# A change to a kernel

A Trainium2 kernel in raw Bass. Each change is traced through the code before it is run; then its result is given, and at the end why.

## The inputs

The reference program's inputs, by name, type and shape:

~~~text
x: float32 [12500, 64]
src: int32 [400000]
dst: int32 [400000]
edge_attr_32: float32 [400000, 32]
L0_gnn_u: float32 [16, 32]
L0_gnn_W1: float32 [192, 64]
L0_gnn_b1: float32 [64]
L0_gnn_W2: float32 [160, 64]
L0_gnn_b2: float32 [64]
L1_gnn_W1: float32 [64, 64]
L1_gnn_b1: float32 [64]
L1_gnn_We1: float32 [32, 64]
L1_gnn_be1: float32 [64]
L1_gnn_bias1: float32 [64]
L1_gnn_W2: float32 [64, 64]
L1_gnn_b2: float32 [64]
L1_gnn_We2: float32 [32, 64]
L1_gnn_be2: float32 [64]
L1_gnn_bias2: float32 [64]
L1_gnn_g1: float32 [64]
L1_gnn_beta1: float32 [64]
L1_gnn_g2: float32 [64]
L1_gnn_beta2: float32 [64]
~~~

## The kernel

This version passes the check below. Parts that the changes do not touch are left out, as marked.

~~~python
import concourse.bass as bass
from concourse import mybir
from contextlib import ExitStack
N, E, P, F, C, G = 12500, 400000, 128, 64, 32, 32
TILES = E // P
S = 5
STEPS = TILES // S
RING = 4
HEAD = 1 + RING
ITERS = (STEPS - HEAD) // RING
assert STEPS == HEAD + ITERS * RING
USES = [len(range(u, STEPS, RING)) for u in range(RING)]
NB = -(-N // P)
NPAD = NB * P
GB = 7
NG = NB // GB
GW = GB * F
REST = N - (NB - 1) * P
PARTS = 3
WIN = PARTS * F // 2
STACK = 3
SPAN = NPAD + P
W0 = F + C
CAT = F + C + 2
ROWS = 125
PER = TILES // ROWS
SCRATCH = 3 * PER * P
EPS = 1e-5
def build(nc, a, out):
    fp32, i32, bf16 = mybir.dt.float32, mybir.dt.int32, mybir.dt.bfloat16
    ALU, ACT, AX = mybir.AluOpType, mybir.ActivationFunctionType, mybir.AxisListType
    ctx = ExitStack()
    with ctx:
        def sb(name, shape, dt=fp32):
            return ctx.enter_context(nc.sbuf_tensor(name, shape, dt))
        def ps(name, shape):
            return ctx.enter_context(nc.psum_tensor(name, shape, fp32))
        def sem(name):
            return ctx.enter_context(nc.semaphore(name))
        def dram(name, shape, dt=fp32):
            return nc.dram_tensor(name, shape, dt).ap()
        source_table = [dram(f"source_table{l}", (NPAD, F)) for l in range(3)]
# ... lines 43 to 47 left out
        along = sb("along", [P, P])
        tri = sb("tri", [P, P])
        ident = sb("ident", [P, P])
        before = sb("before", [P, P])
# ... lines 52 to 68 left out
        first = sb("first", [P, NB + 1])
# ... lines 70 to 100 left out
        tile_rows = xflat[:, 0:2 * GB * P].bitcast(i32).rearrange("p (h q e) -> p h q e", h=2, e=P)
        is_less = xflat[:, 2 * GB * P:3 * GB * P].rearrange("p (q e) -> p q e", e=P)
        xt = sb("xt", [F, 2, GB * P])
        b_rows = sb("b_rows", [P, 2, GB, F])
        index = sb("index", [P, RING, S], i32)
        rows = sb("rows", [P, RING, S, F])
        at = 0
        def part(n, parts=P):
            nonlocal at
            at += n
            return scratch[0:parts, at - n:at]
        eat = part(RING * 2 * P, STACK * C).rearrange("p (u n e) -> p u n e", u=RING, n=2)
# ... lines 113 to 116 left out
        hit = sb("hit", [P, 2, S, P])
        summed_in = sb("summed_in", [P, 2, S, F])
        message = sb("message", [P, RING, S, W0])
        node_idx = sb("node_idx", [P, 2, GB], i32)
        fetched = sb("fetched", [P, 2, GB, W0])
        cat = sb("cat", [P, 2, GB, CAT])
        window_b = window.rearrange("p u s w -> p (u s w)").bitcast(bf16)\
            .rearrange("p (u s w) -> p u s w", u=RING, s=S)
        terms_b = by_rank[:, 0:NB * WIN].bitcast(bf16).rearrange("p (b w) -> p b w", b=NB)
        def within(of, at, n, parts=P):
            return of[:, :, :, :].rearrange("p u s w -> p (u s w)")[0:parts, at:at + n]
        cat_t = sb("cat_t", [CAT, 2, GB * P])
# ... lines 129 to 136 left out
        pre_ps = ps("pre_ps", [P, 2, 512])
        sum_ps = ps("sum_ps", [P, 4, 512])
        turn_ps = sum_ps[:, 2:4, :]
        out_ps = ps("out_ps", [P, 512])
        stat_ps = ps("stat_ps", [P, 512])
        turn = turn_ps.rearrange("p h n -> p (h n)")
        stage = [of[:, 0:GB * W0].rearrange("p (q w) -> p q w", w=W0) for of in
                 (rows.rearrange("p u s f -> p (u s f)"), hit.rearrange("p h s e -> p (h s e)"))]
        pre_wide = pre_ps[:, :, :].rearrange("p h n -> p (h n)")
        weights_in = sem("weights_in")
        firsts_in = sem("firsts_in")
        dst_in = sem("dst_in")
        xt_in = [sem(f"xt_in{h}") for h in range(2)]
        xn_in = sem("xn_in")
        tile_rows_in = [sem(f"tile_rows_in{h}") for h in range(2)]
        b_out = [sem(f"b_out{h}") for h in range(2)]
# ... lines 153 to 181 left out
        places_kept = sem("places_kept")
        cleared = sem("cleared")
        slot = range(RING)
        index_in = {u: sem(f"index_in_{u}") for u in (0, 2)}
        rows_in = [[sem(f"rows_in{l}_{u}") for u in slot] for l in range(3)]
        eat_in = {u: sem(f"eat_in_{u}") for u in (0, 2)}
        ea_in = [sem(f"ea_in_{u}") for u in slot]
        window_in = [sem(f"window_in_{u}") for u in slot]
        place_row_in = [sem(f"place_row_in_{u}") for u in slot]
# ... lines 191 to 193 left out
        pre_done = sem("pre_done")
        added = sem("added")
        message_made = sem("message_made")
# ... lines 197 to 200 left out
        tile_summed = [sem(f"tile_summed{l}") for l in range(3)]
        tile_added = [sem(f"tile_added{l}") for l in range(3)]
# ... lines 203 to 229 left out
        class Count:
            def __init__(self, engine, own):
                self.engine, self.own, self.base, self.n = engine, own, 0, 0
            def note(self, ins):
                ins.then_inc(self.own, 1)
                self.n += 1
            def wait(self):
                self.engine.wait_ge(self.own, self.base + self.n)
            def link(self, ins):
                self.note(ins)
                self.wait()
        def loop(engine, times, body, count=None, per=None):
            start = count.n if count else 0
            body(0, True)
# ... lines 244 to 252 left out
                count.base, count.n = 0, begin + times * per
        class Step:
            def __init__(self, i, j):
                self.i, self.j = i, j
                self.number, self.slot, self.turn = i * RING + j, j % RING, i + j // RING
                self.half = j % 2
                self.pair = self.slot - self.half
            def __add__(self, d):
                return Step(self.i, self.j + d)
            @property
            def opens_pair(self):
                return self.half == 0
            @property
            def both(self):
                return 1 if isinstance(self.number, int) and self.number == STEPS - 1 else 2
            @property
            def real(self):
                return not isinstance(self.number, int) or 0 <= self.number < STEPS
            def loads(self, l, each=16):
                return (self.turn + l * USES[self.slot]) * each + each
            def pair_loads(self, l=0):
                return (self.turn + l * USES[self.pair]) * 16 + 16
        def pipeline(engine, body, lead=0, lag=0):
            for n in range(-lead, HEAD):
                body(Step(0, n))
            tail = -(-lead // RING) or 1
            with engine.Fori(1, ITERS + 1 - tail) as i:
                for j in range(1, RING + 1):
                    body(Step(i, j))
            for n in range(STEPS - tail * RING, STEPS + lag):
                body(Step(0, n))
        def wait(engine, on, value):
            if not isinstance(value, int) or value > 0:
                engine.wait_ge(on, value)
        def column(table, k):
            return table[:, bass.ds(k, 1)]
        def over(row, shape, axis):
            return row.unsqueeze(axis).to_broadcast(shape)
        block = ctx.enter_context(nc.Block())
        def wait_for_table(engine, l):
            if l == 0:
                engine.wait_ge(b_out[1], 16 * NG // 2)
            else:
                engine.wait_ge(table_out[l - 1], 16 * (NG, NG // 2)[l - 1])
        def store_b(sp, g):
            sp.dma_start(source_table[0][g * GB * P:(g + 1) * GB * P, :].rearrange("(b p) f -> p b f", p=P),
                         b_rows[:, g % 2, :, :]).then_inc(b_out[g % 2], 16)
        def turned(g):
            to = (turn, pre_wide)[g % 2]
            return to[:, 0:GB * P].rearrange("p (q w) -> p q w", w=P)
        @block.sync
        def _(sp):
            rank_regs = [ctx.enter_context(sp.register(f"rank{s}")) for s in range(S)]
            sp.dma_start(tile_firsts[:, :], a["first_steps"].rearrange("(q c) -> q c", c=PER)).then_inc(firsts_in, 16)
            loads = [
                (w_ab[:, 0:F], a["L0_gnn_W1"][0:F, :]), (w_ab[:, F:2 * F], a["L0_gnn_W1"][F:2 * F, :]),
                *((w_edge[n * C:(n + 1) * C, n * F:(n + 1) * F], a["L0_gnn_W1"][2 * F:2 * F + C, :]) for n in range(STACK)),
# ... lines 310 to 326 left out
            for to, of in loads:
                sp.dma_start(to, of).then_inc(weights_in, 16)
            assert len(loads) == N_WEIGHTS
            sp.dma_start(dst_i, a["dst_steps"].rearrange("(q c) e -> q (c e)", c=PER)).then_inc(dst_in, 16)
            sp.dma_start(tile_behind[:, :], a["behind_steps"].rearrange("(q c) -> q c", c=PER)).then_inc(dst_in, 16)
            for g in range(NG):
                h = g % 2
                if g >= 2:
                    sp.wait_ge(ab_done, g - 1)
                sp.dma_start(xt[:, h, :], a["x_t"][:, g * GB * P:(g + 1) * GB * P]).then_inc(xt_in[h], 16)
                if g >= 1:
                    sp.wait_ge(ab_kept, g)
                    store_b(sp, g - 1)
            sp.wait_ge(ab_kept, NG)
            store_b(sp, NG - 1)
            def load_index(m):
                sp.dma_start(index[:, m.slot:m.slot + m.both, :], a["src_steps"][bass.ds(m.number, m.both), :, :]
                             .rearrange("k p s -> p k s")).then_inc(index_in[m.slot], 16)
            for n in range(0, RING, 2):
                load_index(Step(0, n))
            sp.wait_ge(places_b_made, 1)
            sp.dma_start(place_rows.rearrange("(q c) e -> q (c e)", c=PER), places_b).then_inc(places_out, 16)
# ... lines 349 to 360 left out
            for h in range(2):
                sp.wait_ge(b_out[h], 16 * NG // 2)
            for l in range(3):
                if l:
                    wait_for_table(sp, l)
                def steps(at, l=l):
                    m = at + 6
                    early = l == 0 and isinstance(m.number, int) and m.number < RING
                    if m.real and m.opens_pair and not early:
                        for u in range(2):
                            wait(sp, rows_in[l][m.slot + u], m.turn * (16 * S))
                        load_index(m)
                    m = at + 5
                    if l == 0 and m.real:
                        wait(sp, pre_done, m.number - RING + 1)
                        sp.reg_load(rank_regs, tile_ranks[:, bass.ds(m.number * S, S)])
                        for s in range(S):
                            r = sp.snap(rank_regs[s], min_val=0, max_val=NPAD)
                            sp.dma_start(window[:, m.slot, s, :], ranked[bass.ds(r, P), :])\
                                .then_inc(window_in[m.slot], 16)
                        wait(sp, spread_made, m.number - RING + 1)
                        sp.dma_start(place_row[:, m.slot, :], place_rows[bass.ds(m.number * S, S), :]
                                     .rearrange("s e -> (s e)").partition_broadcast(P))\
                            .then_inc(place_row_in[m.slot], 16)
                    m = at + 4
                    if l == 0 and m.real and m.opens_pair:
                        wait(sp, pre_done, m.number - RING + 2)
                        sp.dma_start(eat[:, m.slot:m.slot + m.both, :, :],
                                     a["edge_t_steps"][bass.ds(m.number, m.both), :, :, :]
                                     .rearrange("k c n e -> c k n e")).then_inc(eat_in[m.slot], 16)
                    if l == 1 and m.real:
                        wait(sp, tile_summed[l], (m.number - RING + 1) * S)
                        sp.dma_start(message[:, m.slot, :, F:W0], a["edge_steps"][bass.ds(m.number, 1), :, :, :]
                                     .rearrange("k p s c -> (k p) s c")).then_inc(ea_in[m.slot], 16)
                pipeline(sp, steps, lead=6)
                for g in range(NG):
                    sp.wait_ge(rank_kept[l], g + 1)
                    sp.dma_start(sums[l][g * GB * P:(g + 1) * GB * P, :].rearrange("(b p) w -> p b w", p=P),
# ... lines 399 to 426 left out
        def _(pool):
            for m in (tri, ident, before, shift, wrap, ones):
                nc.gpsimd.memset(m[:, :], 0.0 if m in (ident, shift, wrap) else 1.0).then_inc(pool_step, 1)
            nc.gpsimd.memset(unreal[:, :], -1.0).then_inc(pool_step, 1)
            exact = dict(allow_small_or_imprecise_dtypes=True)
            nc.gpsimd.iota(along[:, :], pattern=[[1, P]], base=0, channel_multiplier=0, **exact).then_inc(consts, 1)
            nc.gpsimd.iota(node[:, :], pattern=[[P, NB]], base=0, channel_multiplier=1, **exact).then_inc(consts, 1)
            nc.gpsimd.iota(lane[:, :], pattern=[[1, 1]], base=0, channel_multiplier=1, **exact).then_inc(consts, 1)
            pool.wait_ge(pool_step, 7)
            for m, op, fill, base, ch, st in ((tri, ALU.is_ge, 0.0, 0, 1, -1), (ident, ALU.not_equal, 1.0, 0, 1, -1),
                                              (before, ALU.is_ge, 0.0, -1, -1, 1), (shift, ALU.not_equal, 1.0, -1, 1, -1),
                                              (wrap, ALU.not_equal, 1.0, P - 1, 1, -1),
                                              (unreal, ALU.is_ge, 0.0, -REST, 1, 0)):
                nc.gpsimd.affine_select(out=m[:, :], in_=m[:, :], compare_op=op, fill=fill, base=base,
                                        pattern=[[st, P]], channel_multiplier=ch).then_inc(consts, 1)
            pool.wait_ge(tile_known, 1)
            dst_rows = a["dst_rows"]
            for g in range(NG):
                if g >= 2:
                    pool.wait_ge(rows_compared, g - 1)
                for q in range(GB):
                    b = g * GB + q
                    nc.gpsimd.indirect_dma_start(
                        tile_rows[:, g % 2, q, :], None, dst_rows[:, :],
                        bass.IndirectOffsetOnAxis(ap=tile_of[:, b:b + 1], axis=0)).then_inc(tile_rows_in[g % 2], 16)
            pool.wait_ge(place_known, 1)
            pool.wait_ge(ab_kept, NG)
            pool.wait_ge(term_low, NG)
            for b in range(NB):
                nc.gpsimd.indirect_dma_start(
                    ranked[:, :], bass.IndirectOffsetOnAxis(ap=place[:, b:b + 1], axis=0),
                    terms[:, b, :], None).then_inc(ranked_out, 16)
            for h in range(2):
                pool.wait_ge(b_out[h], 16 * NG // 2)
            for l in range(3):
                def steps(at, l=l):
                    wait(pool, added if l == 0 else tile_summed[l],
                         (at.number - RING + 1) * (1 if l == 0 else S))
                    pool.wait_ge(index_in[at.pair], at.pair_loads(l))
                    pool.nop(nofuse=True)
                    for s in range(S):
                        to = message[:, at.slot, s, 0:F] if l == 1 else rows[:, at.slot, s, :]
                        nc.gpsimd.indirect_dma_start(
                            to, None, source_table[l][:, :],
                            bass.IndirectOffsetOnAxis(ap=index[:, at.slot, s:s + 1], axis=0))\
                            .then_inc(rows_in[l][at.slot], 16)
                pipeline(pool, steps)
                for g in range(NG):
                    h = g % 2
                    if g >= 2:
                        pool.wait_ge(cat_made[l], g - 1)
                    nc.gpsimd.tensor_copy(node_idx[:, h, :], rank_i[:, g * GB:(g + 1) * GB]).then_inc(idx_copied[l], 1)
                    pool.wait_ge(idx_copied[l], g + 1)
                    pool.wait_ge(sums_out[l][h], 16 * (g // 2 + 1))
                    pool.nop(nofuse=True)
                    for q in range(GB):
                        nc.gpsimd.indirect_dma_start(
                            fetched[:, h, q, 0:width[l]], None, sums[l][0:(g + 1) * GB * P, :],
                            bass.IndirectOffsetOnAxis(ap=node_idx[:, h, q:q + 1], axis=0))\
                            .then_inc(fetched_in[l][h], 16)
        @block.tensor
        def _(pe):
# ... lines 489 to 495 left out
            mm(stat_ps[:, 128:128 + NB], before[:, :], t[0][:, :], start=True, stop=True)
            mm(stat_ps[:, 256:256 + NB], ones[:, :], t[0][:, :], start=True, stop=True).then_inc(prefixed, 1)
            pe.wait_ge(weights_in, 16 * N_WEIGHTS)
            pe.wait_ge(globals_ready, 1)
# ... lines 500 to 512 left out
            mm(stat_ps[:, 0:NB], shift[:, :], first[:, 0:NB], start=True, stop=False)
            mm(stat_ps[:, 0:NB], wrap[:, :], first[:, 1:NB + 1], start=False, stop=True).then_inc(last_ps, 1)
            pe.wait_ge(some_known, 1)
            mm(stat_ps[:, 128:128 + NB], before[:, :], some[:, :], start=True, stop=True)
            mm(stat_ps[:, 256:256 + NB], ones[:, :], some[:, :], start=True, stop=True).then_inc(rank_ps, 1)
            pe.wait_ge(moves_known, 1)
            mm(out_ps[0:ROWS, 0:1], tri[0:ROWS, 0:ROWS], moves_upto[:, PER - 1:PER], start=True, stop=True)\
# ... lines 520 to 526 left out
                nc.tensor.transpose(turn_ps[:, c % 2, 0:ROWS], starts[:, c * P:(c + 1) * P], ident[0:ROWS, 0:ROWS])\
                    .then_inc(places_turned, 1)
            def before_relu(m):
                pe.wait_ge(eat_in[m.pair], m.pair_loads())
                wait(pe, added, m.number - 1)
                pe.wait_ge(spread_made, m.number + 1)
                pe.wait_ge(window_in[m.slot], m.loads(0, 16 * S))
                for q in range(0, S, STACK):
                    n = min(STACK, S - q)
                    mm(pre_ps[:, m.half, q * F:(q + n) * F], eat[0:n * C, m.slot, q // STACK, :],
                       w_edge[0:n * C, 0:n * F], start=True, stop=False)
                    for s in range(q, q + n):
                        for c in range(PARTS):
                            one = mm(pre_ps[:, m.half, s * F:(s + 1) * F], spread[:, m.half, s, :],
                                     window_b[:, m.slot, s, c * F:(c + 1) * F], start=False,
                                     stop=(c == PARTS - 1 and s == q + n - 1))
                one.then_inc(pre_done, 1)
            for l in range(3):
                w = width[l]
                def steps(at, l=l, w=w):
                    if l == 0 and (at + 2).real:
                        before_relu(at + 2)
                    if not at.real:
                        return
                    if l == 0:
                        pe.wait_ge(message_made, at.number + 1)
                    else:
                        pe.wait_ge(rows_in[l][at.slot], at.loads(0, 16 * S))
                        if l == 1:
                            pe.wait_ge(ea_in[at.slot], at.loads(0))
                    pe.wait_ge(hit_made[l], at.number + 1)
                    for s in range(S):
                        wait(pe, tile_added[l], at.number * S + (s - 3))
                        mm(sum_ps[0:w, (at.j * S + s) % 4, 0:P], (message if l < 2 else rows)[:, at.slot, s, 0:w],
                           hit[:, at.half, s, :], start=True, stop=True).then_inc(tile_summed[l], 1)
                pipeline(pe, steps, lead=2 if l == 0 else 0)
                pe.wait_ge(tile_added[l], TILES)
                for g in range(NG):
                    if g >= 2:
# ... lines 566 to 596 left out
                def column_sums(g, l, opens=False):
                    pe.wait_ge(node_kept[l], g + 1)
                    mm(stat_ps[:, 0:GW], ones[:, :], conv[:, bass.ds(g * GB, GB), :].rearrange("p q f -> p (q f)"),
                       start=opens, stop=False)
                loop(pe, NG // 2, groups)
                if l:
# ... lines 603 to 606 left out
                    def square_sums(i, peeled, l=l):
                        for h in range(2):
                            pe.wait_ge(squared[l], i * 2 + h + 1)
                            mm(stat_ps[:, 0:GW], ones[:, :], z[:, h, :, :].rearrange("p q f -> p (q f)"),
                               start=(peeled and h == 0), stop=False).then_inc(square_used[l], 1)
                    loop(pe, NG // 2, square_sums)
                    mm(stat_ps[:, (GB - 1) * F:GW], unreal[:, :], z[:, 1, GB - 1, :], start=False, stop=True)\
                        .then_inc(stat_done, 1)
        @block.scalar
        def _(act):
            copy = nc.scalar.copy
            for g in range(NG):
                h = g % 2
                of = (turn, pre_wide)[h][:, 0:GB * P].rearrange("p (q w) -> p q w", w=P)
                act.wait_ge(ab_done, g + 1)
                if g >= 2:
                    act.wait_ge(term_low, g - 1)
                copy(y[:, h, :, :], of[:, :, 0:F])
                copy(terms_b[:, g * GB:(g + 1) * GB, 0:F], of[:, :, 0:F]).then_inc(term_high, 1)
                if g >= 2:
                    act.wait_ge(b_out[h], 16 * (g // 2))
                copy(b_rows[:, h, :, :], of[:, :, F:P]).then_inc(ab_kept, 1)
                act.wait_ge(term_rest, g + 1)
                copy(terms_b[:, g * GB:(g + 1) * GB, F:2 * F], y[:, h, :, :]).then_inc(term_mid, 1)
            for l in range(3):
                w = width[l]
                def steps(at):
                    act.wait_ge(added, at.number + 1)
                    wait(act, tile_summed[0], (at.number - RING + 1) * S)
                    nc.scalar.activation(message[:, at.slot, :, 0:F], summed_in[:, at.half, :, :], ACT.Relu)\
                        .then_inc(message_made, 1)
                if l == 0:
                    pipeline(act, steps)
                for g in range(NG):
                    act.wait_ge(rank_turned[l], g + 1)
                    if g >= 2:
                        act.wait_ge(sums_out[l][g % 2], 16 * (g // 2))
                    copy(stage[g % 2][:, :, 0:w], turned(g)[:, :, 0:w]).then_inc(rank_kept[l], 1)
                def groups(i, peeled, l=l):
                    for h in range(2):
                        g = i * 2 + h
                        act.wait_ge(cat_turned[l], g + 1)
                        if not peeled:
                            act.wait_ge(node_out[l], i * 2 + h - 1)
                        copy(cat_t[:, h, :], turn[0:CAT, 0:GB * P]).then_inc(cat_t_made[l], 1)
                        if l == 0 and not (peeled and h == 0):
                            root(g - 1)
                def root(g):
                    act.wait_ge(var_made, g + 1)
                    nc.scalar.activation(m7[:, 3, :], m7[:, 2, :], ACT.Sqrt, bias=eps[:, :], scale=1.0 / F)\
                        .then_inc(dev_made, 1)
# ... lines 658 to 660 left out
                if l:
                    def squares(i, peeled, l=l):
                        for h in range(2):
                            g = i * 2 + h
                            act.wait_ge(centred[l], g + 1)
                            if not peeled:
                                act.wait_ge(square_used[l], i * 2 + h - 1)
                            nc.scalar.activation(z[:, h, :, :], conv[:, bass.ds(g * GB, GB), :], ACT.Square)\
                                .then_inc(squared[l], 1)
                    loop(act, NG // 2, squares)
                    act.wait_ge(bn_var_made, l)
                    nc.scalar.activation(dev[:, :], var[:, :], ACT.Sqrt, bias=eps[:, :], scale=1.0 / N)\
                        .then_inc(bn_dev_made, 1)
            def last_roots(i, peeled):
                act.wait_ge(last_var_made, i + 1)
                nc.scalar.activation(m14[:, 3, :], m14[:, 2, :], ACT.Sqrt, bias=eps[:, :], scale=1.0 / F)\
                    .then_inc(last_dev_made, 1)
            loop(act, NG // 2, last_roots)
        @block.vector
        def _(dve):
            V = nc.vector
            count = Count(dve, dve_step)
            link = count.link
            def after_norm(src, centre, result, m, n, var_sem, dev_sem, done, g):
                wide = [P, n, F]
                link(V.tensor_reduce(m[:, 0, :], src, AX.X, ALU.add))
                link(V.tensor_scalar(m[:, 1, :], m[:, 0, :], 1.0 / F, None, ALU.mult))
                link(V.tensor_tensor(centre, src, over(m[:, 1, :], wide, 2), ALU.subtract))
                link(V.tensor_tensor(src, centre, centre, ALU.mult))
                V.tensor_reduce(m[:, 2, :], src, AX.X, ALU.add).then_inc(var_sem, 1)
                dve.wait_ge(dev_sem, g + 1)
                link(V.reciprocal(m[:, 4, :], m[:, 3, :]))
                V.tensor_tensor(result, centre, over(m[:, 4, :], wide, 2), ALU.mult).then_inc(done, 1)
            def prefix():
                link(V.tensor_copy(t[1][:, :], stat_ps[:, 256:256 + NB]))
                link(V.tensor_tensor_scan(t[2][:, :], ones[:, 0:NB], t[1][:, :], 0.0, ALU.mult, ALU.add))
                link(V.tensor_tensor(t[3][:, :], t[2][:, :], t[1][:, :], ALU.subtract))
                link(V.tensor_tensor(t[3][:, :], t[3][:, :], stat_ps[:, 128:128 + NB], ALU.add))
# ... lines 699 to 736 left out
            def compare(i, peeled):
                for h in range(2):
# ... lines 739 to 748 left out
                    link(V.tensor_tensor(is_less, tile_rows[:, h, :, :],
                                         over(node[:, bass.ds(g * GB, GB)], [P, GB, P], 2), ALU.is_lt))
                    V.tensor_reduce(t[5][:, bass.ds(g * GB, GB)], is_less, AX.X, ALU.add).then_inc(rows_compared, 1)
            loop(dve, NG // 2, compare, count)
            dve.wait_ge(rows_compared, NG)
# ... lines 754 to 765 left out
            link(V.tensor_tensor(t[5][:, :], t[5][:, :], some[:, :], ALU.mult))
            V.tensor_tensor(place[:, :], t[5][:, :], t[4][:, :], ALU.add).then_inc(place_known, 1)
            dve.wait_ge(row_moves_ps, 1)
            link(V.tensor_copy(row_moves[:, :], out_ps[0:ROWS, 0:1]))
# ... lines 770 to 776 left out
            for l in range(3):
# ... lines 778 to 780 left out
                    dve.wait_ge(places_kept, PER)
                    dve.wait_ge(ranks_in, 16)
                V.memset(by_rank[:, :], 0.0).then_inc(by_rank_cleared, 1)
                def steps(at, l=l, w=w):
                    o, m = at + 3, at + 1
                    if at.real:
                        dve.reg_load(add_regs, tile_ranks[:, bass.ds(at.number * S, S)])
                    if l == 0 and o.real:
                        dve.wait_ge(place_row_in[o.slot], o.loads(0))
                        wait(dve, pre_done, o.number - 1)
                        V.tensor_scalar(spread[:, o.half, :, :].rearrange("p s e -> p (s e)"), place_row[:, o.slot, :],
                                        lane[:, 0:1], None, ALU.is_equal).then_inc(spread_made, 1)
                    if l == 0 and m.real:
                        dve.wait_ge(pre_done, m.number + 1)
                        dve.wait_ge(rows_in[0][m.slot], m.loads(0, 16 * S))
                        wait(dve, message_made, m.number - 1)
                        V.tensor_tensor(summed_in[:, m.half, :, :].rearrange("p s f -> p (s f)"),
                                        pre_ps[:, m.half, 0:S * F],
                                        rows[:, m.slot, :, :].rearrange("p s f -> p (s f)"), ALU.add)\
                            .then_inc(added, 1)
                    if m.real:
                        wait(dve, tile_summed[l], (m.number - 1) * S)
                        V.tensor_tensor(hit[:, m.half, :, :], over(along[:, :], [P, S, P], 1),
                                        over(edge_place[:, bass.ds(m.number * S, S)], [P, S, P], 2), ALU.is_equal)\
                            .then_inc(hit_made[l], 1)
                    if at.real:
                        for s in range(S):
                            r = dve.snap(add_regs[s], min_val=0, max_val=NPAD)
                            at_rank = by_rank[0:w, bass.ds(r, P)]
                            dve.wait_ge(tile_summed[l], at.number * S + s + 1)
                            if isinstance(at.number, int) and at.number == 0 and s == 0:
                                dve.wait_ge(by_rank_cleared, l + 1)
                            else:
                                dve.wait_ge(tile_added[l], at.number * S + s)
                            V.tensor_tensor(at_rank, at_rank, sum_ps[0:w, (at.j * S + s) % 4, 0:P], ALU.add)\
                                .then_inc(tile_added[l], 1)
                pipeline(dve, steps, lead=3 if l == 0 else 1)
                def inputs_of(i, h, l):
                    g = i * 2 + h
                    blocks = bass.ds(g * GB, GB)
                    dve.wait_ge(fetched_in[l][h], i * (16 * GB) + 16 * GB)
                    mask = some[:, blocks]
                    if l == 0:
                        V.tensor_tensor(cat[:, h, :, 0:F], fetched[:, h, :, 0:F], over(mask, [P, GB, F], 2),
                                        ALU.mult).then_inc(cat_made[l], 1)
                    else:
                        if l == 1:
                            link(V.tensor_tensor(edge_cat[:, blocks, 0:C], fetched[:, h, :, F:W0],
                                                 over(mask, [P, GB, C], 2), ALU.mult))
                        count.note(V.tensor_tensor(cat[:, h, :, 0:F], fetched[:, h, :, 0:F],
                                                   over(mask, [P, GB, F], 2), ALU.mult))
                        V.tensor_copy(cat[:, h, :, F:CAT], edge_cat[:, blocks, :])
                        count.wait()
                        V.tensor_tensor(cat[:, h, :, 0:F], cat[:, h, :, 0:F], (xn if l == 1 else conv)[:, blocks, :],
                                        ALU.add).then_inc(cat_made[l], 1)
                def outputs_of(i, h, l):
                    g = i * 2 + h
# ... lines 838 to 869 left out
                    def centre(i, peeled, l=l):
                        for h in range(2):
                            some_blocks = conv[:, bass.ds((i * 2 + h) * GB, GB), :]
                            V.tensor_tensor(some_blocks, some_blocks, over(mean[:, :], [P, GB, F], 1), ALU.subtract)\
                                .then_inc(centred[l], 1)
# ... lines 875 to 881 left out
                    def scale(i, peeled):
                        pair = conv[:, bass.ds(i * 2 * GB, 2 * GB), :]
                        link(V.tensor_tensor(pair, pair, over(gain[:, :], [P, 2 * GB, F], 1), ALU.mult))
                        V.tensor_tensor(pair, pair, over(rows_b[:, 2, :], [P, 2 * GB, F], 1), ALU.add)\
                            .then_inc(conv_ready, 1)
                    loop(dve, NG // 2, scale, count)
            def result(i, peeled):
                pair = bass.ds(i * 2 * GB, 2 * GB)
                yy, zz = (v[:, :, :, :].rearrange("p h q f -> p (h q) f") for v in (y, z))
                link(V.tensor_tensor(yy, conv[:, pair, :], over(gain[:, :], [P, 2 * GB, F], 1), ALU.mult))
                link(V.tensor_tensor(yy, yy, over(rows_b[:, 5, :], [P, 2 * GB, F], 1), ALU.add))
                link(V.tensor_tensor(yy, yy, xn[:, pair, :], ALU.add))
                after_norm(yy, zz, conv[:, pair, :], m14, 2 * GB, last_var_made, last_dev_made, final_made, i)
            loop(dve, NG // 2, result, count)
N_CONSTS = 9
N_WEIGHTS = 28
def kernel(**inputs):
# ... lines 899 to 910 left out
    tiles = ea.reshape(TILES, P, C)[::-1].reshape(STEPS, S, P, C)
    arrays["edge_steps"] = np.ascontiguousarray(tiles.transpose(0, 2, 1, 3))
# ... lines 913 to 916 left out
    handles = {n: nc.dram_tensor(f"in_{n}", v.shape, mybir.dt.from_np(v.dtype), kind="ExternalInput").ap()
               for n, v in arrays.items()}
    out = nc.dram_tensor("out", (N, F), mybir.dt.float32, kind="ExternalOutput").ap()
# ... lines 920 to 923 left out
~~~

## The check

Each version is built for the chip and then run in the instruction-level simulator with its race detector on. The run must end, and the outputs must be finite and agree with the reference within bounds. A version can fail by a data race, a semaphore race, a deadlock, NaN or inf, wrong values, a read of memory that it has not written, or a refusal by the build. The simulator fills memory that was never written with NaN and refuses most reads of bytes that still belong to an earlier tile.

## Change 1, to the kernel above

~~~diff
--- before.py
+++ after.py
@@ -5,11 +5,16 @@
 TILES = E // P
 S = 5
 STEPS = TILES // S
-RING = 4
-HEAD = 1 + RING
-ITERS = (STEPS - HEAD) // RING
-assert STEPS == HEAD + ITERS * RING
-USES = [len(range(u, STEPS, RING)) for u in range(RING)]
+RING = 5
+CYCLE = 30
+CYCLES = -(-STEPS // CYCLE)
+USES = len(range(0, STEPS, RING))
+FAR = STEPS // CYCLE
+FAR_TILES = (2, 5, 5)
+FAR_BY_SP = (0, 14, 14)
+CHUNK = 4
+CHUNKS = P // CHUNK
+TURNS = CYCLE // RING
 NB = -(-N // P)
 NPAD = NB * P
 GB = 7
@@ -101,8 +106,9 @@
         tile_rows = xflat[:, 0:2 * GB * P].bitcast(i32).rearrange("p (h q e) -> p h q e", h=2, e=P)
         is_less = xflat[:, 2 * GB * P:3 * GB * P].rearrange("p (q e) -> p q e", e=P)
         xt = sb("xt", [F, 2, GB * P])
+        far_index = xt[0:1, 0, 0:S * P].bitcast(i32)
         b_rows = sb("b_rows", [P, 2, GB, F])
-        index = sb("index", [P, RING, S], i32)
+        index = sb("index", [P, CYCLE, S], i32)
         rows = sb("rows", [P, RING, S, F])
         at = 0
         def part(n, parts=P):
@@ -119,6 +125,7 @@
         message = sb("message", [P, RING, S, W0])
         node_idx = sb("node_idx", [P, 2, GB], i32)
         fetched = sb("fetched", [P, 2, GB, W0])
+        far = fetched.rearrange("p h q w -> p (h q w)")[:, 0:S * W0].rearrange("p (s w) -> p s w", w=W0)
         cat = sb("cat", [P, 2, GB, CAT])
         window_b = window.rearrange("p u s w -> p (u s w)").bitcast(bf16)\
             .rearrange("p (u s w) -> p u s w", u=RING, s=S)
@@ -143,6 +150,8 @@
         stage = [of[:, 0:GB * W0].rearrange("p (q w) -> p q w", w=W0) for of in
                  (rows.rearrange("p u s f -> p (u s f)"), hit.rearrange("p h s e -> p (h s e)"))]
         pre_wide = pre_ps[:, :, :].rearrange("p h n -> p (h n)")
+        along_ps = out_ps[:, 0:P]
+        tile_sum = [sum_ps[:, s, 0:P] for s in range(4)] + [stat_ps[:, 0:P]]
         weights_in = sem("weights_in")
         firsts_in = sem("firsts_in")
         dst_in = sem("dst_in")
@@ -182,9 +191,13 @@
         places_kept = sem("places_kept")
         cleared = sem("cleared")
         slot = range(RING)
-        index_in = {u: sem(f"index_in_{u}") for u in (0, 2)}
-        rows_in = [[sem(f"rows_in{l}_{u}") for u in slot] for l in range(3)]
-        eat_in = {u: sem(f"eat_in_{u}") for u in (0, 2)}
+        index_in = [sem(f"index_in_{t}") for t in range(TURNS)]
+        rows_in = [sem(f"rows_in_{u}") for u in slot]
+        far_index_in = sem("far_index_in")
+        far_by_sp = sem("far_by_sp")
+        far_by_act = sem("far_by_act")
+        far_by_pool = sem("far_by_pool")
+        eat_in = [sem(f"eat_in_{u}") for u in slot]
         ea_in = [sem(f"ea_in_{u}") for u in slot]
         window_in = [sem(f"window_in_{u}") for u in slot]
         place_row_in = [sem(f"place_row_in_{u}") for u in slot]
@@ -253,34 +266,66 @@
                 count.base, count.n = 0, begin + times * per
         class Step:
             def __init__(self, i, j):
+                i, j = i + j // CYCLE, j % CYCLE
                 self.i, self.j = i, j
-                self.number, self.slot, self.turn = i * RING + j, j % RING, i + j // RING
-                self.half = j % 2
-                self.pair = self.slot - self.half
+                self.number, self.slot, self.half = i * CYCLE + j, j % RING, j % 2
+                self.turn = i * TURNS + j // RING
+                self.far = j == CYCLE - 1 and not (isinstance(i, int) and i >= FAR)
             def __add__(self, d):
                 return Step(self.i, self.j + d)
             @property
-            def opens_pair(self):
-                return self.half == 0
-            @property
-            def both(self):
-                return 1 if isinstance(self.number, int) and self.number == STEPS - 1 else 2
-            @property
             def real(self):
                 return not isinstance(self.number, int) or 0 <= self.number < STEPS
-            def loads(self, l, each=16):
-                return (self.turn + l * USES[self.slot]) * each + each
-            def pair_loads(self, l=0):
-                return (self.turn + l * USES[self.pair]) * 16 + 16
-        def pipeline(engine, body, lead=0, lag=0):
-            for n in range(-lead, HEAD):
+            def loads(self):
+                return self.turn * 16 + 16
+            def row_loads(self, l):
+                turn = self.turn if self.slot < RING - 1 else self.i * (TURNS - 1) + self.j // RING
+                return (turn + l * (USES if self.slot < RING - 1 else USES - FAR)) * (16 * S) + 16 * S
+            def index_loads(self, l):
+                t = self.j // RING
+                return (self.i + l * len(range(t, USES, TURNS))) * 16 + 16
+            def far_loads(self, n, before):
+                return self.i * (16 * n) + 16 * (before + n)
+        def pipeline(engine, body, lead=0):
+            for n in range(-lead, CYCLE):
                 body(Step(0, n))
-            tail = -(-lead // RING) or 1
-            with engine.Fori(1, ITERS + 1 - tail) as i:
-                for j in range(1, RING + 1):
+            with engine.Fori(1, CYCLES - 2) as i:
+                for j in range(CYCLE):
                     body(Step(i, j))
-            for n in range(STEPS - tail * RING, STEPS + lag):
+            for n in range((CYCLES - 2) * CYCLE, STEPS):
                 body(Step(0, n))
+        def load_far_rows(engine, regs, at, l, chunks, landed):
+            first, end = chunks
+            n, tiles = end - first, FAR_TILES[l]
+            if not at.real or isinstance(at.i, int) and at.i >= FAR:
+                return
+            for k in range(n):
+                if 1 + k * (CYCLE - 5) // n == at.j:
+                    if k == 0:
+                        engine.wait_ge(far_index_in, at.i * 16 + (16 * FAR * l + 16))
+                        engine.nop(nofuse=True)
+                    p0 = (first + k) * CHUNK
+                    engine.reg_load(regs, far_index[:, p0 * S:(p0 + CHUNK) * S])
+                    for p in range(CHUNK):
+                        for tile in range(tiles):
+                            r = engine.snap(regs[p * S + tile], min_val=0, max_val=N - 1)
+                            engine.dma_start(far[p0 + p:p0 + p + 1, tile, 0:F], source_table[l][bass.ds(r, 1), :])\
+                                .then_inc(landed, 16)
+        def far_before(l, of):
+            return FAR * sum(of(k) for k in range(l))
+        def far_sp_rows(l):
+            return FAR_BY_SP[l] * CHUNK * FAR_TILES[l]
+        def far_act_rows(l):
+            return FAR_TILES[l] * P - far_sp_rows(l)
+        def far_pool_rows(l):
+            return S - FAR_TILES[l]
+        def wait_for_rows(engine, at, l):
+            if not at.far:
+                engine.wait_ge(rows_in[at.slot], at.row_loads(l))
+                return
+            for of, landed in ((far_sp_rows, far_by_sp), (far_act_rows, far_by_act), (far_pool_rows, far_by_pool)):
+                if of(l):
+                    engine.wait_ge(landed, at.far_loads(of(l), far_before(l, of)))
         def wait(engine, on, value):
             if not isinstance(value, int) or value > 0:
                 engine.wait_ge(on, value)
@@ -303,6 +348,7 @@
         @block.sync
         def _(sp):
             rank_regs = [ctx.enter_context(sp.register(f"rank{s}")) for s in range(S)]
+            far_regs = [ctx.enter_context(sp.register(f"far{s}")) for s in range(CHUNK * S)]
             sp.dma_start(tile_firsts[:, :], a["first_steps"].rearrange("(q c) -> q c", c=PER)).then_inc(firsts_in, 16)
             loads = [
                 (w_ab[:, 0:F], a["L0_gnn_W1"][0:F, :]), (w_ab[:, F:2 * F], a["L0_gnn_W1"][F:2 * F, :]),
@@ -340,9 +386,9 @@
             sp.wait_ge(ab_kept, NG)
             store_b(sp, NG - 1)
             def load_index(m):
-                sp.dma_start(index[:, m.slot:m.slot + m.both, :], a["src_steps"][bass.ds(m.number, m.both), :, :]
-                             .rearrange("k p s -> p k s")).then_inc(index_in[m.slot], 16)
-            for n in range(0, RING, 2):
+                sp.dma_start(index[:, m.j:m.j + RING, :], a["src_steps"][bass.ds(m.number, RING), :, :]
+                             .rearrange("k p s -> p k s")).then_inc(index_in[m.j // RING], 16)
+            for n in range(0, 3 * RING, RING):
                 load_index(Step(0, n))
             sp.wait_ge(places_b_made, 1)
             sp.dma_start(place_rows.rearrange("(q c) e -> q (c e)", c=PER), places_b).then_inc(places_out, 16)
@@ -362,15 +408,20 @@
                 sp.wait_ge(b_out[h], 16 * NG // 2)
             for l in range(3):
                 if l:
+                    sp.wait_ge(tile_summed[l - 1], TILES)
+                    for n in range(0, 3 * RING, RING):
+                        load_index(Step(0, n))
                     wait_for_table(sp, l)
                 def steps(at, l=l):
+                    m = at + 3 * RING
+                    if at.real and m.real and m.slot == 0:
+                        wait(sp, tile_summed[l], (m.number - CYCLE + RING) * S)
+                        load_index(m)
+                    if at.real and at.j == 0 and not (isinstance(at.i, int) and at.i >= FAR):
+                        wait(sp, tile_summed[l], at.number * S)
+                        sp.dma_start(far_index, a["src_steps"][bass.ds(at.number + CYCLE - 1, 1), :, :]
+                                     .rearrange("k p s -> k (p s)")).then_inc(far_index_in, 16)
                     m = at + 6
-                    early = l == 0 and isinstance(m.number, int) and m.number < RING
-                    if m.real and m.opens_pair and not early:
-                        for u in range(2):
-                            wait(sp, rows_in[l][m.slot + u], m.turn * (16 * S))
-                        load_index(m)
-                    m = at + 5
                     if l == 0 and m.real:
                         wait(sp, pre_done, m.number - RING + 1)
                         sp.reg_load(rank_regs, tile_ranks[:, bass.ds(m.number * S, S)])
@@ -382,16 +433,17 @@
                         sp.dma_start(place_row[:, m.slot, :], place_rows[bass.ds(m.number * S, S), :]
                                      .rearrange("s e -> (s e)").partition_broadcast(P))\
                             .then_inc(place_row_in[m.slot], 16)
-                    m = at + 4
-                    if l == 0 and m.real and m.opens_pair:
-                        wait(sp, pre_done, m.number - RING + 2)
-                        sp.dma_start(eat[:, m.slot:m.slot + m.both, :, :],
-                                     a["edge_t_steps"][bass.ds(m.number, m.both), :, :, :]
-                                     .rearrange("k c n e -> c k n e")).then_inc(eat_in[m.slot], 16)
+                        wait(sp, pre_done, m.number - RING + 1)
+                        sp.dma_start(eat[:, m.slot, :, :],
+                                     a["edge_t_steps"][bass.ds(m.number, 1), :, :, :]
+                                     .rearrange("k c n e -> (k c) n e")).then_inc(eat_in[m.slot], 16)
+                    m = at + 5
                     if l == 1 and m.real:
                         wait(sp, tile_summed[l], (m.number - RING + 1) * S)
-                        sp.dma_start(message[:, m.slot, :, F:W0], a["edge_steps"][bass.ds(m.number, 1), :, :, :]
+                        sp.dma_start((far[:, :, F:W0] if m.far else message[:, m.slot, :, F:W0]),
+                                     a["edge_steps"][bass.ds(m.number, 1), :, :, :]
                                      .rearrange("k p s c -> (k p) s c")).then_inc(ea_in[m.slot], 16)
+                    load_far_rows(sp, far_regs, at, l, (0, FAR_BY_SP[l]), far_by_sp)
                 pipeline(sp, steps, lead=6)
                 for g in range(NG):
                     sp.wait_ge(rank_kept[l], g + 1)
@@ -460,16 +512,24 @@
                 pool.wait_ge(b_out[h], 16 * NG // 2)
             for l in range(3):
                 def steps(at, l=l):
-                    wait(pool, added if l == 0 else tile_summed[l],
-                         (at.number - RING + 1) * (1 if l == 0 else S))
-                    pool.wait_ge(index_in[at.pair], at.pair_loads(l))
+                    if at.far:
+                        wait(pool, tile_summed[l], (at.number - CYCLE + 1) * S)
+                    elif l == 0:
+                        wait(pool, added, at.number - RING + 1)
+                    else:
+                        wait(pool, tile_summed[l], (at.number - RING + 1) * S)
+                    if at.slot == 0:
+                        pool.wait_ge(index_in[at.j // RING], at.index_loads(l))
                     pool.nop(nofuse=True)
-                    for s in range(S):
-                        to = message[:, at.slot, s, 0:F] if l == 1 else rows[:, at.slot, s, :]
+                    for s in range(FAR_TILES[l] if at.far else 0, S):
+                        to = far[:, s, 0:F] if at.far else\
+                            message[:, at.slot, s, 0:F] if l == 1 else rows[:, at.slot, s, :]
                         nc.gpsimd.indirect_dma_start(
                             to, None, source_table[l][:, :],
-                            bass.IndirectOffsetOnAxis(ap=index[:, at.slot, s:s + 1], axis=0))\
-                            .then_inc(rows_in[l][at.slot], 16)
+                            bass.IndirectOffsetOnAxis(ap=index[:, at.j, s:s + 1], axis=0))\
+                            .then_inc(far_by_pool if at.far else rows_in[at.slot], 16)
+                if l:
+                    wait_for_table(pool, l)
                 pipeline(pool, steps)
                 for g in range(NG):
                     h = g % 2
@@ -527,10 +587,10 @@
                 nc.tensor.transpose(turn_ps[:, c % 2, 0:ROWS], starts[:, c * P:(c + 1) * P], ident[0:ROWS, 0:ROWS])\
                     .then_inc(places_turned, 1)
             def before_relu(m):
-                pe.wait_ge(eat_in[m.pair], m.pair_loads())
+                pe.wait_ge(eat_in[m.slot], m.loads())
                 wait(pe, added, m.number - 1)
                 pe.wait_ge(spread_made, m.number + 1)
-                pe.wait_ge(window_in[m.slot], m.loads(0, 16 * S))
+                pe.wait_ge(window_in[m.slot], m.turn * (16 * S) + 16 * S)
                 for q in range(0, S, STACK):
                     n = min(STACK, S - q)
                     mm(pre_ps[:, m.half, q * F:(q + n) * F], eat[0:n * C, m.slot, q // STACK, :],
@@ -551,13 +611,14 @@
                     if l == 0:
                         pe.wait_ge(message_made, at.number + 1)
                     else:
-                        pe.wait_ge(rows_in[l][at.slot], at.loads(0, 16 * S))
+                        wait_for_rows(pe, at, l)
                         if l == 1:
-                            pe.wait_ge(ea_in[at.slot], at.loads(0))
+                            pe.wait_ge(ea_in[at.slot], at.loads())
                     pe.wait_ge(hit_made[l], at.number + 1)
                     for s in range(S):
-                        wait(pe, tile_added[l], at.number * S + (s - 3))
-                        mm(sum_ps[0:w, (at.j * S + s) % 4, 0:P], (message if l < 2 else rows)[:, at.slot, s, 0:w],
+                        wait(pe, tile_added[l], at.number * S + (s - 4))
+                        mm(tile_sum[s][0:w, :], far[:, s, 0:w] if at.far else
+                           (message if l < 2 else rows)[:, at.slot, s, 0:w],
                            hit[:, at.half, s, :], start=True, stop=True).then_inc(tile_summed[l], 1)
                 pipeline(pe, steps, lead=2 if l == 0 else 0)
                 pe.wait_ge(tile_added[l], TILES)
@@ -615,6 +676,7 @@
         @block.scalar
         def _(act):
             copy = nc.scalar.copy
+            far_regs = [ctx.enter_context(act.register(f"far_act{s}")) for s in range(CHUNK * S)]
             for g in range(NG):
                 h = g % 2
                 of = (turn, pre_wide)[h][:, 0:GB * P].rearrange("p (q w) -> p q w", w=P)
@@ -630,13 +692,18 @@
                 copy(terms_b[:, g * GB:(g + 1) * GB, F:2 * F], y[:, h, :, :]).then_inc(term_mid, 1)
             for l in range(3):
                 w = width[l]
-                def steps(at):
-                    act.wait_ge(added, at.number + 1)
-                    wait(act, tile_summed[0], (at.number - RING + 1) * S)
-                    nc.scalar.activation(message[:, at.slot, :, 0:F], summed_in[:, at.half, :, :], ACT.Relu)\
-                        .then_inc(message_made, 1)
+                def steps(at, l=l):
+                    load_far_rows(act, far_regs, at, l, (FAR_BY_SP[l], CHUNKS), far_by_act)
+                    if l == 0:
+                        act.wait_ge(added, at.number + 1)
+                        if not at.far:
+                            wait(act, tile_summed[0], (at.number - RING + 1) * S)
+                        nc.scalar.activation(far[:, :, 0:F] if at.far else message[:, at.slot, :, 0:F],
+                                             summed_in[:, at.half, :, :], ACT.Relu).then_inc(message_made, 1)
+                wait_for_table(act, l)
                 if l == 0:
-                    pipeline(act, steps)
+                    act.wait_ge(b_out[0], 16 * NG // 2)
+                pipeline(act, steps)
                 for g in range(NG):
                     act.wait_ge(rank_turned[l], g + 1)
                     if g >= 2:
@@ -781,26 +848,27 @@
                     dve.wait_ge(places_kept, PER)
                     dve.wait_ge(ranks_in, 16)
                 V.memset(by_rank[:, :], 0.0).then_inc(by_rank_cleared, 1)
+                link(V.tensor_copy(along_ps, along[:, :]))
                 def steps(at, l=l, w=w):
                     o, m = at + 3, at + 1
                     if at.real:
                         dve.reg_load(add_regs, tile_ranks[:, bass.ds(at.number * S, S)])
                     if l == 0 and o.real:
-                        dve.wait_ge(place_row_in[o.slot], o.loads(0))
+                        dve.wait_ge(place_row_in[o.slot], o.loads())
                         wait(dve, pre_done, o.number - 1)
                         V.tensor_scalar(spread[:, o.half, :, :].rearrange("p s e -> p (s e)"), place_row[:, o.slot, :],
                                         lane[:, 0:1], None, ALU.is_equal).then_inc(spread_made, 1)
                     if l == 0 and m.real:
                         dve.wait_ge(pre_done, m.number + 1)
-                        dve.wait_ge(rows_in[0][m.slot], m.loads(0, 16 * S))
+                        wait_for_rows(dve, m, l)
                         wait(dve, message_made, m.number - 1)
-                        V.tensor_tensor(summed_in[:, m.half, :, :].rearrange("p s f -> p (s f)"),
-                                        pre_ps[:, m.half, 0:S * F],
-                                        rows[:, m.slot, :, :].rearrange("p s f -> p (s f)"), ALU.add)\
+                        V.tensor_tensor(summed_in[:, m.half, :, :],
+                                        pre_ps[:, m.half, 0:S * F].rearrange("p (s f) -> p s f", f=F),
+                                        far[:, :, 0:F] if m.far else rows[:, m.slot, :, :], ALU.add)\
                             .then_inc(added, 1)
                     if m.real:
                         wait(dve, tile_summed[l], (m.number - 1) * S)
-                        V.tensor_tensor(hit[:, m.half, :, :], over(along[:, :], [P, S, P], 1),
+                        V.tensor_tensor(hit[:, m.half, :, :], over(along_ps, [P, S, P], 1),
                                         over(edge_place[:, bass.ds(m.number * S, S)], [P, S, P], 2), ALU.is_equal)\
                             .then_inc(hit_made[l], 1)
                     if at.real:
@@ -812,7 +880,7 @@
                                 dve.wait_ge(by_rank_cleared, l + 1)
                             else:
                                 dve.wait_ge(tile_added[l], at.number * S + s)
-                            V.tensor_tensor(at_rank, at_rank, sum_ps[0:w, (at.j * S + s) % 4, 0:P], ALU.add)\
+                            V.tensor_tensor(at_rank, at_rank, tile_sum[s][0:w, :], ALU.add)\
                                 .then_inc(tile_added[l], 1)
                 pipeline(dve, steps, lead=3 if l == 0 else 1)
                 def inputs_of(i, h, l):
~~~

### Trace

1. Hunks in order.
   - Constants: RING 5, CYCLE 30, FAR steps, per-engine shares.
   - `far_index` over `xt`; `index` becomes [P, 30, 5].
   - `far` over `fetched`.
   - `along_ps` in bank `out_ps`; fifth `tile_sum` in bank `stat_ps`.
   - Semaphores: `index_in` per turn, `rows_in` shared by layers, four far ones, `eat_in` per slot.
   - `Step`, `pipeline` and the helpers are rewritten.
   - SP: far registers, index groups of five, far index, window and eat at +6, `edge_steps` at +5, far rows.
   - Pool: far tiles, table wait.
   - PE: new waits, `tile_sum`, far operand.
   - ACT: far rows in every layer.
   - DVE: `along_ps`, far operand, `tile_sum`.

2. Step arithmetic. TILES = 3125, STEPS = 625 = 20·30 + 25, CYCLES = 21, USES = 125, FAR = 20, TURNS = 6. The pipeline runs n up to 29, then `Fori(1, 19)` covers steps 30..569, and the tail covers 570..624. `Step(0, 570)` becomes i = 19, j = 0. `Step(0, -6)` becomes i = -1, j = 24, slot 4, number -6. CYCLE is even and divisible by 5, so half and slot continue across cycles. The largest look-ahead in the loop is i = 18, j = 29 + 15, which is step 584, still real. No step is lost.

3. Index groups. Can `load_index` overwrite indices in use? Group m replaces steps m-30..m-26 and waits for `tile_summed >= (m.number - 25) * S`, which includes tile 4 of step m-26, the far one. Initial groups are 0, 5, 10; the others come at `at = m - 15`, the last at 605 for 620. Counts per layer: turns 0..4 have 21, turn 5 has 20, and `index_loads` uses `len(range(t, USES, TURNS))`. Pool waits at slot 0 and serves the next four steps in its own order. Later layers reload only after `tile_summed[l - 1] >= TILES`. Safe.

4. `rows_in` counts. Slots 0..3 get 125 loads per layer. Slot 4 gets 125 - 20 = 105: turn `i * 5 + j // 5`, with j = 4, 9, 14, 19, 24. The last, i = 20 and j = 24, is turn 104. In layer 1 the base is 105. Each load adds 80. Pool issues step n only after step n-5 was added or summed, so two groups never share the count in flight. The different formula for slot 4 agrees with the skipped far steps.

5. Far index. SP at j = 0 waits `tile_summed[l] >= at.number * S`, so the previous far step is summed and every register read for it is over. At layer starts the value 0 is skipped, but SP has waited for all 3125 sums of the layer before. Both readers wait `at.i * 16 + (16 * FAR * l + 16)`: 16 first, 320 at i = 19, 336 at the start of layer 1. Before layer 0's far index, `xt` was last read before `ab_done`, and the `b_out` waits follow from it. The layout `k (p s)` matches the offset `p0 * S` and register `p * S + tile`.

6. Far rows coverage. Layer 0: ACT takes 32 chunks for tiles 0 and 1, 256 rows, and Pool takes tiles 2..4. Layers 1 and 2: SP has chunks 0..13, 14·4·5 = 280 rows, ACT 18·4·5 = 360, sum 640. Trips are at `1 + k * 25 // n`; the last are j = 25 for n = 32, j = 24 for n = 14, and 17·25//18 = 23, j = 24, for n = 18. All come before j = 29. The `k == 0` trip is at j = 1, after the index was requested.

7. Are far completions confused? Layer 1, i = 0: ACT's base is 20·256 rows, then + 360; SP's base is 0; Pool's is 20·3, but its layer 1 share is zero and `if of(l)` skips it. The consumer waits for the full total of each semaphore. The Trainium skill's DMA page warns that two transfers sharing a semaphore do not identify which has landed; a total that includes every issued row avoids that, and the next cycle is issued only after the sum. The counts climb above 300,000 on ACT; the Trainium skill does not say a ceiling.

8. `far` reuse. ACT and SP start cycle i through the far index, itself behind the previous far sum. Pool waits `(at.number - CYCLE + 1) * S` directly. In layer 0 DVE reads far, `added` rises, ACT writes the Relu over it, and PE waits `message_made`. In layer 1 columns F:W0 come through `ea_in[4]`, whose count includes far steps; the PE waits `at.loads()`. Reads of `fetched` by `cat_made` precede the table, and all three writers wait for the table. The next `fetched` gathers follow `sums_out`, which follow all tile sums. Closed for the printed users; lines hiding other views are left out.

9. Deadlock around j = 0. SP at 30i waits for sums through 30i-1. Windows, place rows and eat are already requested through 30i+5, while PE needs at+2 and DVE at+3. ACT at j = 1 needs that index, having already made the message of 30i-1 and of 30i. Index groups are requested through at least 30i+10. In layer 1, `edge_steps` through 30i+4 are out. At the start, SP at = 0 needs `pre_done >= 2`, given by PE at -2 and -1. At the tail, i = 20 has no far step and every helper excludes it. No cycle.

10. Message ring. Step 34 uses slot 4 after `tile_summed >= 150`, so step 24's reads are over. A far step skips the ring wait because it writes elsewhere. `eat` waits `pre_done >= m - 4`, exactly its five-slot reuse.

11. PSUM. Does tile s overwrite an unread sum? PE waits `number * S + (s - 4)`, the completion of the same s one step earlier. The five outputs lie in five banks, four in `sum_ps` and one in `stat_ps`; statistics there are consumed before DVE's first `hit_made` of a layer. `along_ps` is written by DVE behind `link`, before any hit; PE's printed pipeline leaves `out_ps` alone. The total stays 8 banks. `hit` has one PSUM input and one SBUF input, legal for VectorE. The uses of `out_ps` in left-out lines are not judged.

12. Space. `index` grows 520 B, `rows` 1280 B, `message` 1920 B per partition. The scratch total cannot be seen. The overall SBUF total cannot be formed from the printed lines. Twenty more registers on ACT and SP have no stated limit.

13. Weighing. No fault follows from the printed lines. Residual risk is the build (space, registers) and hidden aliases of `fetched` or `xt`. The riskiest new access is the single-row DMA into `far` at j = 1, closed by `wait(sp, tile_summed[l], at.number * S)` before the far index load. The forecast is a pass.

Verdict before the run: it passes the check (chance of passing: 72 in 100).

### Result

The version passed the check.

## Why change 1 passed

A near version failed with a semaphore race:

~~~text
SemaphoreRace: SP (I-7500) increments semaphore 165:ea_in_4 from 80 to 96 and is not ordered after PE (I-31342)'s wait for it >= 80, which can be met by SP (I-7207) (incremented it to 80) and also by this update: on hardware the wait may pass after either.
~~~

From that version to this one:

~~~diff
--- before.py
+++ after.py
@@ -304,4 +304,5 @@
                     if k == 0:
                         engine.wait_ge(far_index_in, at.i * 16 + (16 * FAR * l + 16))
+                        engine.nop(nofuse=True)
                     p0 = (first + k) * CHUNK
                     engine.reg_load(regs, far_index[:, p0 * S:(p0 + CHUNK) * S])
@@ -439,8 +440,5 @@
                     m = at + 5
                     if l == 1 and m.real:
-                        if m.far:
-                            wait(sp, tile_summed[l], (m.number - CYCLE + 1) * S)
-                        else:
-                            wait(sp, tile_summed[l], (m.number - RING + 1) * S)
+                        wait(sp, tile_summed[l], (m.number - RING + 1) * S)
                         sp.dma_start((far[:, :, F:W0] if m.far else message[:, m.slot, :, F:W0]),
                                      a["edge_steps"][bass.ds(m.number, 1), :, :, :]
~~~

The near version broke at the `edge_steps` load of a far step in layer 1. It writes `far`, not the message ring, but still increments `ea_in[4]`, the semaphore of every slot-4 step.

PE waits 80 for step 24 (fifth load). Step 29 is far and its load raises the count from 80 to 96. The passing version puts `wait(sp, tile_summed[l], (m.number - RING + 1) * S)` before it: (29 - 4) * 5 = 125 sums, which exist only after PE passed its wait for step 24.

The near version gave far steps `(m.number - CYCLE + 1) * S`. At step 29 that is 0, so `wait` emits nothing. This value protects the `far` buffer and not the semaphore. The message names this: `ea_in_4` goes "from 80 to 96" unordered after PE's "wait for it >= 80". That I-31342 is step 24's wait and I-7500 step 29's load is likely, from the counts.

The deciding rule is the message's: a wait must not be meetable by a later increment that is ordered neither after the wait nor after the increments it counts. The Trainium skill's DMA page gives the chip side: two DMAs in flight on one semaphore can fill the count before the first has landed. The near version on a chip: not run. The other differing line, `engine.nop(nofuse=True)`, follows a wait on `far_index_in` that both versions have and increments no semaphore, so it does not order `ea_in[4]`.

The same wait protects `far` too: step 59 needs 275 sums, which include step 29.

The trace in hindsight. The pass was reached without testing the real risk. Step 8 took `ea_in[4]`, "whose count includes far steps", but asked only for the right total, not whether step 29's increment could come before PE's wait for 80. Step 7 held the shared-semaphore rule and applied it only to the far row counts.

Step 10 is false in "A far step skips the ring wait because it writes elsewhere": ACT and Pool skip it, but SP's `edge_steps` load keeps it, with value 125 at step 29.

Step 3 calls step m-26 "the far one". That holds only for the group at j = 25; the bound itself is right for every group.

Step 11 leaned on left-out lines for `out_ps` and `stat_ps`, step 8 for other views of `fetched`. Step 12 left space and registers open; the result settles that the build accepts both.

To carry over. When some steps of a ring are redirected to another buffer but keep incrementing the ring slot's semaphore, check that each such increment is still ordered after the consumer's wait for the previous count, or after the increments which that wait counts. A wait that protects only the new buffer does not do this.
